# A change to a kernel

A Trainium2 kernel in raw Bass. Each change is traced through the code before it is run; then its result is given, and at the end why.

## The inputs

The reference program's inputs, by name, type and shape:

~~~text
L0_attn_x: float32 [4, 512, 512]
L0_attn_wq_a: float32 [128, 512]
L0_attn_q_a_ln_w: float32 [128]
L0_attn_wq_b: float32 [4096, 128]
L0_attn_wkv_a: float32 [96, 512]
L0_attn_kv_a_ln_w: float32 [32]
L0_attn_wkv_b: float32 [6144, 32]
L0_attn_wo: float32 [512, 4096]
L0_ffn_w_gate: float32 [1376, 512]
L0_ffn_w_up: float32 [1376, 512]
L0_ffn_w_down: float32 [512, 1376]
L0_c: float32 [4, 512]
L0_wmod: float32 [512, 3072]
~~~

## The kernel

This version passes the check below. Parts that the changes do not touch are left out, as marked.

~~~python
from contextlib import ExitStack
import concourse.bass as bass
from concourse import mybir
F32 = mybir.dt.float32
F32R = mybir.dt.float32r
I32 = mybir.dt.int32
BF16 = mybir.dt.bfloat16
ALU = mybir.AluOpType
ACT = mybir.ActivationFunctionType
AX = mybir.AxisListType
P = 128
B, S, D = 4, 512, 512
H, NOPE, ROPE, VD, KVR, QR = 32, 64, 64, 128, 32, 128
HALF = ROPE // 2
I = 1376
TC = S // P
KC = D // P
IC = (I + P - 1) // P
HG = 4
G = H // HG
QD = KVR + ROPE
QW = HG * QD
QA = QR + KVR + ROPE
TRI = P * TC * (TC + 1) // 2
ONE = 1
NEG = -3.0e38
EPS_LN, EPS_RMS, EPS_BIT = 1e-5, 1e-6, 1e-5
MSCALE = 0.1 * 4.852030263919617 + 1.0
SCALE = (NOPE + ROPE) ** -0.5 * MSCALE * MSCALE
SC_ORDER = [3, 2, 0, 1]
SC_BANK = {3: (0, 0), 2: (1, 0), 0: (1, 384), 1: (0, 0)}
# ... lines 32 to 38 stand in the diff
def adaln_block(nc, x, wa, wqn, wkn, wqp, wv, wo, wg, wu, wd, qln, kvln, cT, wmod, cos, sin2, out, mod_dram):
    top = [(nc.sbuf_base + 31) // 32 * 32]
    def place(name, shape, dt=F32, at=None):
        size = 2 if dt is BF16 else 4
        for n in shape[1:]:
            size *= n
        off = top[0] if at is None else at
        t = nc.alloc_sbuf_tensor_at(name, list(shape), dt, offset=off)
        end = (off + size + 31) // 32 * 32
        assert end <= nc.sbuf_usable_end, name
        if at is None:
            top[0] = end
        return t, end
    ident, _ = place("ident", (P, P))
    ones, _ = place("ones", (P, P))
    mask, _ = place("mask", (P, S))
    cos_sb, _ = place("cos_sb", (P, TC, HALF))
    sin_sb, _ = place("sin_sb", (P, TC, 2, HALF))
    junk, e = place("junk", (P, IC * D // 4 // 2), at=top[0])
    below, _ = place("below", (P, 2, KC * I // 4), at=e)
    g_sb, _ = place("g_sb", (P, G, D))
    wq_sb, _ = place("wq_sb", (P, G * QW))
    wa_sb, _ = place("wa_sb", (P, KC, QA))
    kvln_sb, _ = place("kvln_sb", (P, KVR))
    qln_sb, _ = place("qln_sb", (P, 1))
    gate_raw, _ = place("gate_raw", (P, KC, I), at=top[0])
    gate_w, _ = place("gate_w", (P, KC, I), F32R)
    up_raw, _ = place("up_raw", (P, KC, I), at=top[0])
    up_w, _ = place("up_w", (P, KC, I), F32R)
    down_raw, _ = place("down_raw", (P, IC, D), at=top[0])
    down_w, _ = place("down_w", (P, IC, D), F32R)
    bit, _ = place("bit", (P, 32))
    mod_all, _ = place("mod_all", (P, 4, KC, B))
# ... lines 72 to 84 stand in the diff
    small_c, _ = place("small_c", (P, 96))
    shared = top[0]
    q_hi, e = place("q_hi", (P, 2, S), F32R, at=shared)
    q_lo, e = place("q_lo", (P, 2, S), F32R, at=e)
    rot, e = place("rot", (P, 2, 2, 2, HG, HALF), at=e)
    rb, e = place("rb", (P, 2, TC, HG, KVR), at=e)
    pr, e = place("pr", (P, 2, TRI), at=e)
    pts, e = place("pts", (P, HG, TRI), at=e)
    rsb, e = place("rsb", (P, S), at=e)
    qs, e = place("qs", (P, 2, TC, HG, QD), at=e)
    stat, e = place("stat", (P, 64), at=e)
    wo_g, e = place("wo_g", (P, HG, D), at=e)
    wv_g, e = place("wv_g", (P, HG, KVR), at=e)
    below_p, e = place("below_p", (P, 2, IC * D // H), BF16, at=e)
    xn, e = place("xn", (P, TC, D), at=shared)
    h2, e = place("h2", (P, KC, S), at=e)
    xn_a, hT = xn, h2
    stage, _ = place("stage", (P, 2, KC, 2 * D), at=e)
    h2_hi, e = place("h2_hi", (P, KC, S), F32R, at=e)
    h2_lo, e = place("h2_lo", (P, KC, S), F32R, at=e)
    gcopy, e = place("gcopy", (P, 2, S), at=e)
    inter, e = place("inter", (P, 2, S), at=e)
    i_hi, e = place("i_hi", (P, 2, S), F32R, at=e)
    i_lo, e = place("i_lo", (P, 2, S), F32R, at=e)
    qa_sb, e = place("qa_sb", (P, TC, QA), at=e)
    qtok, e = place("qtok", (P, TC, QR), at=e)
    scr, e = place("scr", (P, TC, QR), at=e)
    krot, e = place("krot", (P, 2, TC, 2, HALF), at=e)
    mrow, _ = place("mrow", (B, 6, D), at=e)
    c_t, ce_t, cs_t = small_c[:, 0:16], small_c[:, 16:32], small_c[:, 32:48]
    ctx = ExitStack()
    ps = ctx.enter_context(nc.psum_tensor("ps", [P, 8, 512], F32))
    def sem(name):
        return ctx.enter_context(nc.semaphore(name))
    su_w = [sem(f"su_w{i}") for i in range(3)]
    su_stage = [sem(f"su_stage{i}") for i in range(2)]
# ... lines 121 to 133 left out
    su_wqps = sem("su_wqps")
# ... lines 135 to 142 left out
    su_bit = sem("su_bit")
    su_tern = sem("su_tern")
# ... lines 145 to 147 left out
    x_in = sem("x_in")
    ga_in = sem("ga_in")
    gb_in = sem("gb_in")
    moda_done = sem("moda_done")
    modc_done = sem("modc_done")
    x2_done = sem("x2_done")
    yp_done = sem("yp_done")
# ... lines 155 to 168 left out
    qnT_done = sem("qnT_done")
    kh_done = sem("kh_done")
    kl_done = sem("kl_done")
# ... lines 172 to 202 left out
    from_one = [x2_done, y_done, yp_done, y_out, s_done, av_done, pts_act, pts_dve, rsb_done, qg_abs, qg_rot, qh_done,
                ql_done, s_red, ut_done, q_tr, in_done, gw_used, g_done, below_done, tern_done]
    def alone(eng):
        eng.sem_inc(waits_passed, 1)
    x_v = x.rearrange("b (t p) d -> b p t d", p=P)
    out_v = out.rearrange("b (t p) d -> b p t d", p=P)
    N_CHAIN_A, N_CHAIN_C = 50, 48
    def rsqrt(dve, link, linked, y, v, a, t, eps):
        link(dve.tensor_scalar(a, v, eps, None, ALU.add))
# ... lines 212 to 214 left out
        link(dve.tensor_scalar(y.bitcast(I32), t.bitcast(I32), -1.0, float(0x5f3759df), ALU.mult, ALU.add))
        linked()
        for _ in range(3):
# ... lines 218 to 221 left out
            link(dve.scalar_tensor_tensor(y, t, 1.5, y, ALU.add, ALU.mult))
            linked()
    def linker(eng, chain, base):
# ... lines 225 to 228 left out
        def linked():
            eng.wait_ge(chain, base + n[0])
        return n, link, linked
    def pe_rows(pe, bb, half, pair):
        pe.wait_ge(xa_done, (bb + 1) * TC)
        for k in range(2 * half, 2 * half + 2):
            for t in range(TC):
                m = pe.transpose(ps[:, pair + k % 2, t * P:(t + 1) * P], xn_a[:, t, k * P:(k + 1) * P], ident[:])
            m.then_inc(tra_done, 1)
# ... lines 238 to 252 left out
    def act_rows(act, bb, half, pair):
        if half == 0:
            act.wait_ge(moda_done, bb + 1)
        for k in range(2 * half, 2 * half + 2):
            act.wait_ge(tra_done, bb * KC + k + 1)
            act.activation(hT[:, k, :], ps[:, pair + k % 2, :], ACT.Identity, bias=mod_a[:, 0, k:k + 1],
                           scale=mod_a[:, 1, k:k + 1]).then_inc(hT_done, 1)
# ... lines 260 to 264 left out
    def act_latents_t(act, bb, pair):
        act.wait_ge(lat_tr, bb * 2 + 1)
        act.activation(qnT[:], ps[:, pair, :], ACT.Copy, scale=qln_sb[:, 0:1]).then_inc(qnT_done, 1)
        act.wait_ge(lat_tr, bb * 2 + 2)
        act.activation(k_hi[0:QD, :], ps[0:QD, pair + 1, :], ACT.Copy).then_inc(kh_done, 1)
# ... lines 270 to 277 stand in the diff
        def root():
            linked()
            alone(dve)
            for t in range(TC):
                link(dve.bn_aggr(small_a[:, 24 + 2 * t:26 + 2 * t], small_a[:, 6 * t:6 * t + 6]))
            linked()
            rsqrt(dve, link, linked, small_a[:, 32:36], mv[:, :, 1], small_a[:, 64:68], small_a[:, 72:76], EPS_LN)
        def rows():
            for t in range(TC):
                dve.tensor_scalar(xn_a[:, t, :], x_sb[:, t, :], small_a[:, 24 + 2 * t:25 + 2 * t],
                                  small_a[:, 32 + t:33 + t], ALU.subtract, ALU.mult).then_inc(xa_done, 1)
        def norms():
            dve.wait_ge(qa_done, bb + 1)
            for t in range(TC):
                link(dve.tensor_tensor_reduce(scr[:, t, :], qa_sb[:, t, 0:QR], qa_sb[:, t, 0:QR], 1.0 / QR, 0.0,
                                              ALU.mult, ALU.add, small_a[:, 40 + t:41 + t]))
                link(dve.tensor_tensor_reduce(krot[:, 0, t, 0, :], qa_sb[:, t, QR:QR + KVR],
                                              qa_sb[:, t, QR:QR + KVR], 1.0 / KVR, 0.0,
                                              ALU.mult, ALU.add, small_a[:, 44 + t:45 + t]))
            linked()
            rsqrt(dve, link, linked, small_a[:, 48:56], small_a[:, 40:48], small_a[:, 64:72], small_a[:, 72:80],
                  EPS_RMS)
        def latents():
            for t in range(TC):
                link(dve.tensor_scalar(qtok[:, t, :], qa_sb[:, t, 0:QR], small_a[:, 48 + t:49 + t], None, ALU.mult))
                link(dve.scalar_tensor_tensor(kt_sb[:, t, 0:KVR], qa_sb[:, t, QR:QR + KVR],
                                              small_a[:, 52 + t:53 + t], kvln_sb[:], ALU.mult, ALU.mult))
            xk = qa_sb[:, :, QR + KVR:QA].rearrange("p t (e j) -> p t e j", e=2)
            link(dve.tensor_tensor(krot[:, 0], xk, cos_sb[:].unsqueeze(2).broadcast_to((P, TC, 2, HALF)), ALU.mult))
            link(dve.tensor_tensor(krot[:, 1], xk, sin_sb[:], ALU.mult))
            linked()
            dve.tensor_tensor(kt_sb[:, :, KVR:KVR + HALF], krot[:, 0, :, 0], krot[:, 1, :, 1],
                              ALU.add).then_inc(tok_done, 1)
# ... lines 311 to 317 stand in the diff
                          ALU.subtract).then_inc(kl_done, 1)
    with nc.Block() as block:
        @block.sync
        def _(sp):
            for s_ in from_one:
# ... lines 323 to 334 stand in the diff
            sp.dma_start(cos_sb[:], cos.rearrange("(t p) j -> p t j", p=P)).then_inc(su_const, 16)
# ... lines 336 to 341 stand in the diff
            sp.dma_start(down_raw[:, 0:IC - 1, :],
                         wd[0:(IC - 1) * P, :].rearrange("(k p) n -> p k n", p=P)).then_inc(su_w[2], 16)
            sp.dma_start(down_raw[0:rows_of(IC - 1), IC - 1, :], wd[(IC - 1) * P:, :]).then_inc(su_w[2], 16)
            sp.wait_ge(su_gate, 4)
# ... lines 346 to 351 stand in the diff
        def _(pool):
            pool.memset(ident[:], 0.0).then_inc(su_id, 1)
            pool.memset(ones[:], 1.0).then_inc(su_id, 1)
            pool.memset(mask[:], 0.0).then_inc(su_id, 1)
            pool.memset(down_raw[:, IC - 1, :], 0.0).then_inc(su_pad, 1)
            pool.wait_ge(su_id, 3)
            pool.affine_select(out=ident[:], in_=ident[:], compare_op=ALU.not_equal, fill=1.0, base=0,
                               pattern=[[-1, P]], channel_multiplier=1).then_inc(su_id, 1)
            pool.affine_select(out=mask[:], in_=mask[:], compare_op=ALU.is_ge, fill=NEG, base=S - P,
                               pattern=[[-1, S]], channel_multiplier=1).then_inc(su_id, 1)
        @block.scalar
        def _(act):
            act.wait_ge(su_c, 16)
            act.activation(ce_t, c_t, ACT.Exp, scale=-1.0).then_inc(su_exp, 1)
            def sums(n, raw, need):
                act.wait_ge(su_w[n], need)
                flat = raw[:].rearrange("p a b -> p (a b)")
                q = flat.shape[1] // 4
                for i in range(4):
                    if 4 * n + i >= 1:
# ... lines 372 to 391 stand in the diff
                pe.wait_ge(su_stage[i % 2], 16 * (i // 2 + 1))
                for n in range(2):
                    if 2 * i + n >= 2:
                        pe.wait_ge(su_modsb, 2 * i + n - 1)
                    for k in range(KC):
                        m = pe.matmul(ps[0:B, n, :], cs_t[:, k * B:(k + 1) * B], stage[:, i % 2, k, n * D:(n + 1) * D],
                                      start=(k == 0), stop=(k == KC - 1))
# ... lines 399 to 411 stand in the diff
                for k in range(KC):
                    i = (n * KC + k) * B
# ... lines 414 to 438 stand in the diff
            dve.tensor_scalar(ce_t, ce_t, 1.0, None, ALU.add).then_inc(su_silu, 1)
            dve.wait_ge(su_silu, 1)
            dve.reciprocal(cs_t, ce_t).then_inc(su_silu, 1)
            dve.wait_ge(su_silu, 2)
            dve.tensor_tensor(cs_t, cs_t, c_t, ALU.mult).then_inc(su_silu, 1)
            def modulation(i):
                dve.wait_ge(su_modps, i + 1)
# ... lines 446 to 452 stand in the diff
                dve.wait_ge(su_bit, n * 5 + 2)
                dve.tensor_scalar(bit[:, 18 + n:19 + n], bit[:, 15 + n:16 + n], EPS_BIT, 0.5, ALU.add,
                                  ALU.mult).then_inc(su_bit, 1)
                if n == 0:
                    dve.tensor_copy(bit[:, 24:25], bit[:, 15:16]).then_inc(su_bit, 1)
                else:
                    dve.tensor_tensor(bit[:, 24 + n:25 + n], bit[:, 23 + n:24 + n], bit[:, 15 + n:16 + n],
                                      ALU.mult).then_inc(su_bit, 1)
                dve.wait_ge(su_bit, n * 5 + 3)
                dve.tensor_scalar(bit[:, 21 + n:22 + n], bit[:, 18 + n:19 + n], -1.0, None, ALU.mult).then_inc(su_bit, 1)
            def ternary_gate():
                rf, wf = (a[:].rearrange("p a b -> p (a b)") for a in (gate_raw, gate_w))
                q = rf.shape[1] // 4
                for i in range(4):
                    sl = slice(i * q, (i + 1) * q)
                    if i >= 2:
                        dve.wait_ge(su_tern, 2 * i - 2)
                    dve.tensor_scalar(below[:, i % 2, :], rf[:, sl], bit[:, 21:22], None, ALU.is_lt).then_inc(su_tern, 1)
# ... lines 471 to 492 stand in the diff
            dve.wait_ge(su_gate, 1)
            dve.tensor_scalar(gates, gates, 0.0, 2.0, ALU.is_ge, ALU.mult).then_inc(su_gate, 1)
            dve.wait_ge(su_gate, 2)
# ... lines 496 to 507 stand in the diff
    def low(eng, b, t):
        eng.wait_ge(h2hi_done, b * TC + t + 1)
        cols = slice(t * P, (t + 1) * P)
        eng.tensor_tensor(h2_lo[:, :, cols], h2[:, :, cols], h2_hi[:, :, cols].bitcast(F32),
                          ALU.subtract).then_inc(h2lo_done, 1)
    def steps(eng, b, step):
        with eng.Fori(0, H // 8 - 1) as it:
            for j in range(8):
                step(b * H + it * 8, b * G + it * 2, it * 2, j, False)
        it = H // 8 - 1
        for j in range(8):
            step(b * H + it * 8, b * G + it * 2, it * 2, j, True)
    def batches(eng, batch):
        batch(0, True, True)
        with eng.Fori(1, B - 1) as b:
            batch(b, True, False)
        batch(B - 1, False, False)
    START = [("Q", 0), ("Q", 1), ("Q", 2), ("X", 0), ("Q", 3), ("S", 0)]
# ... lines 526 to 533 stand in the diff
    with nc.Block() as block:
        @block.sync
        def _(sp):
            def batch(b, with_next, first):
                if first:
                    with sp.Fori(0, G) as g:
                        sp.wait_ge(gw_used, ONE + g)
                        alone(sp)
                        sp.dma_start(wo_g[:], wo[:, bass.ds(g * HG, HG), :]).then_inc(gw_in, 16)
                        sp.dma_start(wv_g[:], wv[:, bass.ds(g * HG, HG), :]).then_inc(gw_in, 16)
                if with_next:
                    sp.wait_ge(x2_done, ONE + (b + 1) * TC)
                    alone(sp)
                    sp.dma_start(x_sb[:], x_v[b + 1]).then_inc(x_in, 16)
                    sp.dma_start(ga_sb[:], mod_dram[b + 1, 2 * D:3 * D].partition_broadcast(P)).then_inc(ga_in, 16)
                for t in range(TC):
                    sp.wait_ge(y_done, ONE + b * TC + t + 1)
                    alone(sp)
                    sp.dma_start(out_v[b, :, t, :], ut_sb[:, t, 0:D]).then_inc(y_out, 16)
                if with_next:
# ... lines 554 to 557 left out
        def _(pool):
            def rotate(pb, p, G_par, tc, first):
                pool.wait_ge(qg_rot, ONE + (pb + p + 1) * 2)
                if not first:
# ... lines 562 to 564 left out
                pool.tensor_tensor(o[:, :, KVR:KVR + HALF], r[:, 0, 0], r[:, 1, 1], ALU.add).then_inc(qs_done, 1)
                pool.tensor_tensor(o[:, :, KVR + HALF:QD], r[:, 0, 1], r[:, 1, 0], ALU.add).then_inc(qs_done, 1)
            def batch(b, with_next, first):
                def step(ub, gb, gl, j, last):
                    pool.wait_ge(rs_done, ub + j + 1)
                    alone(pool)
                    pool.tensor_copy(rb[:, j // 4, :, j % 4, :],
                                     stat[:, 32 + 4 * (j % 4):36 + 4 * (j % 4)].unsqueeze(2).broadcast_to((P, TC, KVR))
# ... lines 573 to 579 left out
                if with_next:
                    for p in range(7):
                        rotate((b + 1) * H, p, p // 4, p % 4, p < 4)
                for t in range(TC):
                    pool.wait_ge(yp_done, ONE + b * TC + t + 1)
                    pool.tensor_tensor(ut_sb[:, t, 0:D], ut_sb[:, t, D:2 * D], ut_sb[:, t, 0:D],
                                       ALU.add).then_inc(y_done, 1)
# ... lines 587 to 590 left out
        def _(act):
            def q_abs(ub, p, first, bank=7):
                act.wait_ge(qg_rot, ONE + (ub + p + 1) * 2)
                if not first:
                    act.wait_ge(q_tr, ONE + ub + 4 * (p // 4 - 1))
                act.activation(qs[:, (p // 4) % 2, p % 4, :, 0:KVR],
                               ps[:, bank, 0:HG * KVR].rearrange("p (h c) -> p h c", h=HG), ACT.Copy).then_inc(qg_abs, 1)
            def q_high(ub, v, bank=5):
# ... lines 599 to 601 left out
                act.activation(q_hi[0:QD, v % 2, :], ps[0:QD, bank, :], ACT.Copy).then_inc(qh_done, 1)
            def exps(ub, x_):
                act.wait_ge(negm, ub + x_ + 1)
                for i, qc in enumerate(SC_ORDER):
                    n = (qc + 1) * P
                    pp = pr[:, x_ % 2, P_OFF[qc]:P_OFF[qc] + n]
                    m = act.activation(pp, pp, ACT.Exp, bias=stat[:, 8 + 4 * (x_ % 2) + qc:9 + 4 * (x_ % 2) + qc],
                                       scale=SCALE, accum_out=stat[:, 16 + 4 * (x_ % 4) + qc:17 + 4 * (x_ % 4) + qc])
                m.then_inc(p_done, 1)
            def batch(b, with_next, first):
                exps(b * H, 0)
                q_high(b * H, 2)
                def step(ub, gb, gl, j, last):
# ... lines 615 to 624 left out
                    if first and j % 4 == 1:
                        act.wait_ge(gw_used, ONE + gb + g + 1)
                        act.activation(g_sb[:, bass.ds(gl + g, 1), :], ps[:, 6:7, :], ACT.Copy).then_inc(g_done, 1)
# ... lines 628 to 643 left out
                for n, (kind, ic) in enumerate(ffn_order(with_next)):
                    pair = 4 + 2 * (n % 2)
                    if kind != "F":
# ... lines 647 to 657 left out
            def piece(bb, kind, i, pair):
                if kind == "R":
                    act_rows(act, bb, i, pair)
                elif kind == "L":
                    act_latents(act, bb, pair)
                elif kind == "T":
                    act_latents_t(act, bb, pair)
                elif kind == "Q":
                    for p in parts_of(i):
                        q_abs(bb * H, p, p < 4, pair + p % 2)
                elif kind == "X":
                    for v in range(2):
                        q_high(bb * H, v, pair + v)
            for n, (kind, i) in enumerate(START):
                piece(0, kind, i, 6 - 2 * (n % 2))
# ... lines 673 to 702 stand in the diff
                    n = (qc + 1) * P
                    o = ps[:, base + bank, off:off + n]
                    q = slice(qc * P, (qc + 1) * P)
                    pe.matmul(o, q_hi[0:QD, w % 2, q], k_hi[0:QD, 0:n], start=True, stop=False)
                    pe.matmul(o, q_hi[0:QD, w % 2, q], k_lo[0:QD, 0:n], start=False, stop=False)
                    pe.matmul(o, q_lo[0:QD, w % 2, q], k_hi[0:QD, 0:n], start=False, stop=True).then_inc(s_done, 1)
            def piece(bb, kind, i, pair):
                if kind == "R":
                    pe_rows(pe, bb, i, pair)
                elif kind == "L":
                    pe_latents(pe, bb, pair)
                elif kind == "T":
                    pe_latents_t(pe, bb, pair)
                elif kind == "Q":
                    if i == 0:
                        pe.wait_ge(qnT_done, bb + 1)
                    for p in parts_of(i):
                        q_gen(bb * H, p, 0, pair + p % 2)
                elif kind == "X":
                    for v in range(2):
                        q_transpose(bb * H, v, pair + v)
                elif kind == "S":
                    pe.wait_ge(kh_done, bb + 1)
                    pe.wait_ge(kl_done, bb + 1)
                    scores(bb * H, 0, SC_ORDER[:3], pair)
            def free(bb, kind, i):
                if kind == "F":
                    pe.wait_ge(in_done, ONE + (bb - 1) * IC + i + 1)
                elif kind == "R":
                    pe.wait_ge(hT_done, bb * KC + 2 * i + 2)
                elif kind == "L":
                    pe.wait_ge(qa_done, bb + 1)
                elif kind == "T":
                    pe.wait_ge(qnT_done, bb + 1)
                    pe.wait_ge(kl_done, bb + 1)
                elif kind == "Q":
                    pe.wait_ge(qg_abs, ONE + bb * H + parts_of(i)[-1] + 1)
                elif kind == "X":
                    pe.wait_ge(qh_done, ONE + bb * H + 2)
                    pe.wait_ge(ql_done, ONE + bb * H + 2)
            def batch(b, with_next, first):
                scores(b * H, 0, SC_ORDER[3:], 4)
                pe.wait_ge(in_done, ONE + b * IC)
                pe.wait_ge(qg_abs, ONE + b * H + 7)
# ... lines 747 to 754 stand in the diff
                                      start=(g == 0), stop=(g == G - 1))
                    if G - 1 in gs:
                        m.then_inc(op_done, 1)
                def step(ub, gb, gl, j, last):
# ... lines 759 to 762 left out
                    for kc in range(TC):
                        for qc in range(kc, TC):
                            off = T_OFF[kc] + (qc - kc) * P
                            m = pe.transpose(ps[:, 2 + off // 512, off % 512:off % 512 + P],
                                             pr[:, j % 2, P_OFF[qc] + kc * P:P_OFF[qc] + (kc + 1) * P], ident[:])
                    m.then_inc(pt_done, 1)
                    if not (last and j + 7 >= 8):
                        if j == 0:
                            pe.wait_ge(s_red, ONE + (ub + 2) * 4)
                        q_gen(ub, j + 7, gl)
                    if not (last and j + 2 >= 8):
                        scores(ub, j + 2, SC_ORDER[:3])
                    if not (last and j + 3 >= 8):
                        q_transpose(ub, j + 3)
                    if first and j % 4 == 1:
                        pe.wait_ge(gw_in, (gb + g + 1) * 32)
                        pe.wait_ge(ut_done, ONE + gb + g)
                        for h in range(HG):
                            m = pe.matmul(ps[h * KVR:(h + 1) * KVR, 6, :], wv_g[:, h, :], wo_g[:, h, :],
                                          start=True, stop=True)
                        m.then_inc(gw_used, 1)
                    if j % 4 == 3:
                        if first:
# ... lines 786 to 788 left out
                        for qc in range(TC):
                            m = pe.transpose(ps[:, 6, qc * P:(qc + 1) * P],
                                             rb[:, g, qc].rearrange("p h c -> p (h c)"), ident[:])
                        m.then_inc(r_done, 1)
                    if not (last and j + 2 >= 8):
                        scores(ub, j + 2, SC_ORDER[3:])
                    if last and j == 6:
                        pe.wait_ge(s_red, ONE + (ub + H // 4) * 4)
                        pe.wait_ge(g_done, ONE + G)
                        pe.wait_ge(ut_done, ONE + gb + 1)
                        out_rows(0, range(G - 1))
                    if last and j == 7:
                        out_rows(1, range(G - 1))
                    if j % 4 == 3:
# ... lines 803 to 805 left out
                        for kc in range(TC):
                            for h in range(HG):
                                m = pe.matmul(ps[h * KVR:(h + 1) * KVR, 6, kc * P:], kt_sb[:, kc, 0:KVR],
# ... lines 809 to 812 left out
                def rows_t(t):
                    pe.wait_ge(xc_done, b * TC + t + 1)
                    for k in range(KC):
                        m = pe.transpose(ps[:, ROW_BANK[t], k * P:(k + 1) * P], xn[:, t, k * P:(k + 1) * P], ident[:])
                    m.then_inc(trc_done, 1)
                out_rows(2, range(2))
                pe.wait_ge(ut_done, ONE + (b + 1) * G)
# ... lines 820 to 828 stand in the diff
                        for k in range(KC):
                            for i, a in enumerate((h2_hi, h2_lo)):
                                m = pe.matmul(ps[0:M, bank, cols], w[:, k, ic * P:ic * P + M], a[:, k, cols],
                                              start=(k == 0 and i == 0), stop=(k == KC - 1 and i == 1))
                        if cols.stop == S:
                            m.then_inc(s_, 1)
                pe.wait_ge(tern_done, ONE + 2 * H)
                pe.wait_ge(h2hi_done, b * TC + 2)
# ... lines 837 to 843 stand in the diff
                def down(ic):
                    M = rows_of(ic)
                    pe.wait_ge(ihi_done, b * IC + ic + 1)
                    pe.wait_ge(ilo_done, b * IC + ic + 1)
# ... lines 848 to 855 left out
                order = ffn_order(with_next)
                for n, (kind, ic) in enumerate(order):
# ... lines 858 to 862 left out
                    if kind != "F":
# ... lines 864 to 868 left out
                if with_next:
# ... lines 870 to 877 left out
        def _(dve):
            def q_rot(ub, p, bank=7):
# ... lines 880 to 882 left out
                xq = ps[:, bank, HG * KVR:QW].rearrange("p (e h j) -> p e h j", e=2, h=HG)
# ... lines 884 to 888 left out
                                  sin_sb[:, tc].unsqueeze(2).broadcast_to((P, 2, HG, HALF)),
                                  ALU.mult).then_inc(qg_rot, 1)
            def q_low(ub, v, bank=5):
# ... lines 892 to 898 stand in the diff
                    if i != 2:
# ... lines 900 to 907 stand in the diff
                if w >= 2:
                    dve.wait_ge(p_done, ub + w - 1)
# ... lines 910 to 916 stand in the diff
                    dve.wait_ge(pt_done, ub + j + 1)
                    dve.wait_ge(av_done, ONE + gb + g)
                    dve.tensor_copy(pts[:, j % 4, ACT_COLS:TRI], ps[:, 4, 0:TRI - ACT_COLS]).then_inc(pts_dve, 1)
# ... lines 920 to 923 left out
                    if not (last and j + 2 >= 8):
                        maxes(ub, j + 2)
                    if not (last and j + 3 >= 8):
                        q_low(ub, j + 3)
                    if j % 4 == 3:
# ... lines 929 to 931 left out
                        dve.tensor_tensor(ut_sb[:, :, bass.ds((gl + g) * P, P)],
                                          ps[:, 6, :].rearrange("p (t n) -> p t n", t=TC),
                                          rsb[:].rearrange("p (t n) -> p t n", t=TC), ALU.mult).then_inc(ut_done, 1)
                    if first:
# ... lines 936 to 938 left out
                        for n, raw, w in ((1, up_raw, up_w), (2, down_raw, down_w)):
                            q = raw[:].shape[1] * raw[:].shape[2] // H
                            parts.append((n, q) + tuple(a[:].rearrange("p a b -> p (a b)")[:, bass.ds(u * q, q)]
                                                        for a in (raw, w)))
                        for n, q, raw, w in parts:
                            dve.tensor_scalar(below_p[:, n - 1, 0:q], raw, bit[:, 21 + n:22 + n], None,
                                              ALU.is_lt).then_inc(below_done, 1)
                        for n, q, raw, w in parts:
                            dve.wait_ge(below_done, ONE + u * 2 + n)
                            dve.scalar_tensor_tensor(w, raw, bit[:, 18 + n:19 + n], below_p[:, n - 1, 0:q], ALU.is_gt,
# ... lines 949 to 951 left out
                dve.tensor_copy(mod_c[:], mod_all[:, 2:4, :, b]).then_inc(modc_done, 1)
                dve.wait_ge(ga_in, (b + 1) * 16)
                for ts in ((0, 1), (2,), (3,)):
# ... lines 955 to 959 left out
                    for t in ts:
                        dve.tensor_tensor(ut_sb[:, t, 0:D], ut_sb[:, t, 0:D], x_sb[:, t, :],
                                          ALU.add).then_inc(x2_done, 1)
# ... lines 963 to 966 left out
                    alone(dve)
# ... lines 968 to 973 left out
                    for i, t in enumerate(ts):
                        dve.tensor_scalar(xn[:, t, :], ut_sb[:, t, 0:D], small_c[:, 12 + 2 * i:13 + 2 * i],
                                          small_c[:, 16 + i:17 + i], ALU.subtract, ALU.mult).then_inc(xc_done, 1)
# ... lines 977 to 985 stand in the diff
                        continue
                    if kind != "F":
                        piece(b + 1, kind, ic, pair)
                        continue
# ... lines 990 to 1002 left out
                    if with_next and ic in DVE_AFTER:
                        for i in DVE_AFTER[ic]:
                            pieces[i]()
                if with_next:
                    piece(b + 1, "S", 0, pair)
                dve.wait_ge(gb_in, (b + 1) * 16)
                for t in range(TC):
                    dve.wait_ge(dn_done, b * TC + t + 1)
                    dve.scalar_tensor_tensor(ut_sb[:, t, D:2 * D], ps[:, t, :], bit[:, 26:27], gb_sb[:], ALU.mult,
                                             ALU.mult).then_inc(yp_done, 1)
                assert n_c[0] == N_CHAIN_C, n_c[0]
            def piece(bb, kind, i, pair):
                if kind == "T":
                    dve_key_low(dve, bb, pair)
                elif kind == "Q":
                    for p in parts_of(i):
                        q_rot(bb * H, p, pair + p % 2)
                elif kind == "X":
                    for v in range(2):
                        q_low(bb * H, v, pair + v)
                elif kind == "S":
                    maxes(bb * H, 0, pair)
# ... lines 1025 to 1028 left out
def rope_tables():
    import math
    import numpy as np
    base, factor, orig = 10000.0, 128.0, 1024
    def corr_dim(r):
        return ROPE * math.log(orig / (r * 2 * math.pi)) / (2 * math.log(base))
# ... lines 1035 to 1039 left out
    extra = 1.0 / base ** (np.arange(0, ROPE, 2, dtype=np.float32) / ROPE)
# ... lines 1041 to 1044 left out
def kernel(L0_attn_x, L0_attn_wq_a, L0_attn_q_a_ln_w, L0_attn_wq_b, L0_attn_wkv_a, L0_attn_kv_a_ln_w, L0_attn_wkv_b,
# ... lines 1046 to 1050 left out
    wq = np.asarray(L0_attn_wq_b).reshape(H, NOPE + ROPE, QR)
    wkv = np.asarray(L0_attn_wkv_b).reshape(H, NOPE + VD, KVR)
    kv_a = np.asarray(L0_attn_wkv_a)
    wa = con(np.concatenate([np.asarray(L0_attn_wq_a), kv_a[:KVR], kv_a[KVR::2], kv_a[KVR + 1::2]], 0).T)
    pe = wq[:, NOPE:].reshape(G, HG, HALF, 2, QR)
    cos, sin2 = rope_tables()
    arrays = {
        "x": con(L0_attn_x),
        "wa": wa,
        "wqn": con(wq[:, :NOPE].transpose(1, 0, 2)),
        "wkn": con(wkv[:, :NOPE].transpose(1, 0, 2)),
        "wqp": con(pe.transpose(4, 0, 3, 1, 2).reshape(QR, G, 2, HG * HALF)),
        "wv": con(wkv[:, NOPE:].transpose(1, 0, 2)),
        "wo": con(np.asarray(L0_attn_wo).reshape(D, H, VD).transpose(2, 1, 0)),
        "wg": con(np.asarray(L0_ffn_w_gate).T),
        "wu": con(np.asarray(L0_ffn_w_up).T),
        "wd": con(np.asarray(L0_ffn_w_down).T),
        "qln": con(np.asarray(L0_attn_q_a_ln_w).reshape(QR, 1)),
        "kvln": con(L0_attn_kv_a_ln_w),
        "cT": con(np.asarray(L0_c).T.reshape(KC, P, B).transpose(1, 0, 2).reshape(P, KC * B)),
# ... lines 1071 to 1081 left out
~~~

## The check

Each version is built for the chip and then run in the instruction-level simulator with its race detector on. The run must end, and the outputs must be finite and agree with the reference within bounds. A version can fail by a data race, a semaphore race, a deadlock, NaN or inf, wrong values, a read of memory that it has not written, or a refusal by the build. The simulator fills memory that was never written with NaN and refuses most reads of bytes that still belong to an earlier tile.

## Change 1, to the kernel above

~~~diff
--- before.py
+++ after.py
@@ -32,7 +32,7 @@
 P_OFF = {3: 0, 2: 512, 0: 896, 1: 1024}
 T_OFF = {0: 0, 1: 512, 3: 896, 2: 1024}
 ACT_COLS = 1024
-DVE_AFTER = {0: (2,), 4: (3, 4)}
+DVE_AFTER = {1: (0, 1), 2: (2, 3), 5: (4,), 6: (5,)}
 ROW_BANK = (4, 5, 0, 1)
 def rows_of(ic):
     return min(P, I - ic * P)
@@ -72,13 +72,13 @@
     x_sb, _ = place("x_sb", (P, TC, D))
     wqn_t, _ = place("wqn_t", (NOPE, H, QR), at=top[0])
     ut_sb, _ = place("ut_sb", (P, TC, 2 * D))
+    wkn_t, _ = place("wkn_t", (NOPE, H, KVR), at=top[0])
     ga_sb, _ = place("ga_sb", (P, D))
     gb_sb, _ = place("gb_sb", (P, D))
     mod_a, _ = place("mod_a", (P, 2, KC))
     mod_c, _ = place("mod_c", (P, 2, KC))
     qnT, _ = place("qnT", (P, S))
     kt_sb, _ = place("kt_sb", (P, TC, QD))
-    wkn_t, _ = place("wkn_t", (NOPE, H, KVR), at=top[0])
     k_hi, _ = place("k_hi", (P, S), F32R)
     k_lo, _ = place("k_lo", (P, S), F32R)
     small_a, _ = place("small_a", (P, 96))
@@ -270,8 +270,9 @@
     def dve_projections(dve, bb):
         n, link, linked = linker(dve, chain_a, bb * N_CHAIN_A)
         mv = small_a[:, 24:32].rearrange("p (t e) -> p t e", e=2)
+        def modulation():
+            dve.tensor_copy(mod_a[:], mod_all[:, 0:2, :, bb]).then_inc(moda_done, 1)
         def statistics():
-            dve.tensor_copy(mod_a[:], mod_all[:, 0:2, :, bb]).then_inc(moda_done, 1)
             dve.wait_ge(x_in, (bb + 1) * 16)
             for t in range(TC):
                 link(dve.bn_stats(small_a[:, 6 * t:6 * t + 6], x_sb[:, t, :]))
@@ -311,7 +312,7 @@
             dve.tensor_tensor(kt_sb[:, :, KVR + HALF:QD], krot[:, 0, :, 1], krot[:, 1, :, 0],
                               ALU.add).then_inc(tok_done, 1)
             assert n[0] == N_CHAIN_A, n[0]
-        return [statistics, root, rows, norms, latents]
+        return [modulation, statistics, root, rows, norms, latents]
     def dve_key_low(dve, bb, pair):
         dve.wait_ge(kh_done, bb + 1)
         dve.tensor_tensor(k_lo[0:QD, :], ps[0:QD, pair + 1, :], k_hi[0:QD, :].bitcast(F32),
@@ -323,12 +324,11 @@
                 sp.sem_inc(s_, ONE)
             sp.dma_start(c_t, cT).then_inc(su_c, 16)
             wmod_v = wmod.rearrange("(k p) n -> p k n", p=P)
-            for i in range(2):
-                sp.dma_start(stage[:, i % 2], wmod_v[:, :, i * 1024:(i + 1) * 1024]).then_inc(su_stage[i % 2], 16)
-            sp.dma_start(gate_raw[:], wg.rearrange("(k p) n -> p k n", p=P)).then_inc(su_w[0], 16)
+            sp.dma_start(stage[:, 0], wmod_v[:, :, 0:1024]).then_inc(su_stage[0], 16)
+            sp.dma_start(x_sb[:], x_v[0]).then_inc(x_in, 16)
+            sp.dma_start(stage[:, 1], wmod_v[:, :, 1024:2048]).then_inc(su_stage[1], 16)
             sp.wait_ge(su_modps, 2)
             sp.dma_start(stage[:, 0], wmod_v[:, :, 2048:3072]).then_inc(su_stage[0], 16)
-            sp.dma_start(x_sb[:], x_v[0]).then_inc(x_in, 16)
             sp.dma_start(wqn_t[:], wqn).then_inc(su_qk, 16)
             sp.dma_start(wkn_t[:], wkn).then_inc(su_qk, 16)
             sp.dma_start(wa_sb[:], wa.rearrange("(k p) n -> p k n", p=P)).then_inc(su_wa, 16)
@@ -336,6 +336,7 @@
             sp.dma_start(sin_sb[:], sin2.rearrange("(t p) e j -> p t e j", p=P)).then_inc(su_const, 16)
             sp.dma_start(qln_sb[:], qln).then_inc(su_const, 16)
             sp.dma_start(kvln_sb[:], kvln.partition_broadcast(P)).then_inc(su_const, 16)
+            sp.dma_start(gate_raw[:], wg.rearrange("(k p) n -> p k n", p=P)).then_inc(su_w[0], 16)
             sp.dma_start(up_raw[:], wu.rearrange("(k p) n -> p k n", p=P)).then_inc(su_w[1], 16)
             sp.dma_start(wq_sb[:].rearrange("p (g a n) -> p g a n", g=G, a=3)[:, :, 1:3, :], wqp).then_inc(su_wqp, 16)
             sp.wait_ge(su_pad, 1)
@@ -346,6 +347,7 @@
             sp.dma_start(mod_dram, mrow[:]).then_inc(su_gst, 16)
             sp.wait_ge(su_gst, 16)
             sp.wait_ge(su_wqp, 16)
+            sp.wait_ge(su_wqps, 2)
             sp.dma_start(ga_sb[:], mod_dram[0, 2 * D:3 * D].partition_broadcast(P)).then_inc(ga_in, 16)
             sp.dma_start(gb_sb[:], mod_dram[0, 5 * D:6 * D].partition_broadcast(P)).then_inc(gb_in, 16)
         @block.gpsimd
@@ -372,20 +374,20 @@
                         act.wait_ge(su_sum, 4 * n + i)
                     act.activation(junk[:].bitcast(BF16)[:, 0:q], flat[:, i * q:(i + 1) * q], ACT.Abs,
                                    accum_out=bit[:, 4 * n + i:4 * n + i + 1]).then_inc(su_sum, 1)
-            sums(0, gate_raw, 16)
             def queries(i):
                 act.wait_ge(su_wqps, i + 1)
                 act.activation(wq_sb[:].rearrange("p (g a n) -> p g a n", g=G, a=3)[:, 4 * i:4 * i + 4, 0, :],
                                ps[:, 3 - i, :].rearrange("p (g n) -> p g n", g=4), ACT.Copy).then_inc(su_wqsb, 1)
-            queries(0)
             act_rows(act, 0, 0, 4)
             act_rows(act, 0, 1, 6)
-            sums(1, up_raw, 16)
             act_latents(act, 0, 4)
-            sums(2, down_raw, 32)
-            queries(1)
+            queries(0)
+            sums(0, gate_raw, 16)
             act.wait_ge(su_const, 64)
             act_latents_t(act, 0, 6)
+            queries(1)
+            sums(1, up_raw, 16)
+            sums(2, down_raw, 32)
         @block.tensor
         def _(pe):
             def modulation(i):
@@ -399,13 +401,14 @@
                     m.then_inc(su_modps, 1)
             def weight_sum(n):
                 pe.wait_ge(su_sum, 4 * n + 4)
-                pe.matmul(ps[:, 7, n * 4:n * 4 + 4], ones[:], bit[:, 4 * n:4 * n + 4], start=True,
+                pe.matmul(ps[:, 0, n * 4:n * 4 + 4], ones[:], bit[:, 4 * n:4 * n + 4], start=True,
                           stop=True).then_inc(su_sumps, 1)
             pe.wait_ge(su_silu, 3)
             modulation(0)
             modulation(1)
             pe.wait_ge(su_id, 5)
-            weight_sum(0)
+            pe_rows(pe, 0, 0, 4)
+            pe_rows(pe, 0, 1, 6)
             modulation(2)
             pe.wait_ge(su_modsb, 6)
             for n, a in enumerate((0, 1, 3, 4)):
@@ -414,25 +417,24 @@
                     m = pe.transpose(ps[:, 2, i:i + B], mrow[:, a, k * P:(k + 1) * P], ident[0:B, 0:B])
             m.then_inc(su_mt, 1)
             def queries(i):
-                for h in range(i * H // 2, (i + 1) * H // 2):
-                    m = pe.matmul(ps[:, 3 - i, (h % 16) * KVR:(h % 16 + 1) * KVR], wqn_t[:, h, :], wkn_t[:, h, :],
-                                  start=True, stop=True)
-                m.then_inc(su_wqps, 1)
+                for h in range(i * H // 4, (i + 1) * H // 4):
+                    m = pe.matmul(ps[:, 3 - h // 16, (h % 16) * KVR:(h % 16 + 1) * KVR], wqn_t[:, h, :],
+                                  wkn_t[:, h, :], start=True, stop=True)
+                if i % 2 == 1:
+                    m.then_inc(su_wqps, 1)
             pe.wait_ge(su_qk, 32)
             queries(0)
-            pe_rows(pe, 0, 0, 4)
-            pe.wait_ge(su_bit, 3)
-            pe_rows(pe, 0, 1, 6)
             pe.wait_ge(su_wa, 16)
             pe_latents(pe, 0, 4)
+            queries(1)
             pe.wait_ge(su_modall, 1)
-            queries(1)
-            weight_sum(1)
-            pe.wait_ge(su_bit, 6)
+            queries(2)
             pe_latents_t(pe, 0, 6)
-            pe.wait_ge(qnT_done, 1)
-            pe.wait_ge(kl_done, 1)
-            weight_sum(2)
+            queries(3)
+            for n in range(3):
+                if n >= 1:
+                    pe.wait_ge(su_bit, 5 * n - 4)
+                weight_sum(n)
         @block.vector
         def _(dve):
             dve.wait_ge(su_exp, 1)
@@ -446,7 +448,7 @@
                 dve.tensor_copy(mrow[:, i, :], ps[0:B, i % 2, :]).then_inc(su_modsb, 1)
             def thresholds(n):
                 dve.wait_ge(su_sumps, n + 1)
-                dve.tensor_reduce(bit[:, 12 + n:13 + n], ps[:, 7, n * 4:n * 4 + 4], AX.X, ALU.add).then_inc(su_bit, 1)
+                dve.tensor_reduce(bit[:, 12 + n:13 + n], ps[:, 0, n * 4:n * 4 + 4], AX.X, ALU.add).then_inc(su_bit, 1)
                 dve.wait_ge(su_bit, n * 5 + 1)
                 dve.tensor_scalar(bit[:, 15 + n:16 + n], bit[:, 12 + n:13 + n], 1.0 / (I * D), None,
                                   ALU.mult).then_inc(su_bit, 1)
@@ -471,22 +473,19 @@
                     dve.wait_ge(su_tern, 2 * i + 1)
                     dve.scalar_tensor_tensor(wf[:, sl], rf[:, sl], bit[:, 18:19], below[:, i % 2, :],
                                              ALU.is_gt, ALU.subtract).then_inc(su_tern, 1)
-            for i in range(4):
+            shifts, statistics, root, rows, norms, latents = dve_projections(dve, 0)
+            statistics()
+            root()
+            rows()
+            for i in range(6):
                 modulation(i)
-            thresholds(0)
-            dve.wait_ge(su_bit, 5)
-            modulation(4)
-            modulation(5)
             dve.wait_ge(su_mt, 1)
             dve.tensor_copy(mod_all[:].rearrange("p a k b -> p (a k b)"), ps[:, 2, 0:4 * KC * B]).then_inc(su_modall, 1)
             dve.wait_ge(su_modall, 1)
             scales = mod_all[:].rearrange("p (e f) k b -> p e f (k b)", f=2)[:, :, 1, :]
             dve.tensor_scalar(scales, scales, 1.0, None, ALU.add).then_inc(su_modall, 1)
             dve.wait_ge(su_modall, 2)
-            statistics, root, rows, norms, latents = dve_projections(dve, 0)
-            statistics()
-            root()
-            rows()
+            shifts()
             gates = mrow[:].rearrange("b (e f) n -> b e f n", e=2)[:, :, 2, :]
             size = mrow[:].rearrange("b (e f) n -> b e f n", e=2)[:, :, 0, :]
             dve.scalar_tensor_tensor(size, gates, -1.0, gates, ALU.mult, ALU.max).then_inc(su_gate, 1)
@@ -496,12 +495,13 @@
             dve.tensor_scalar(gates, gates, -1.0, None, ALU.add).then_inc(su_gate, 1)
             dve.wait_ge(su_gate, 3)
             dve.scalar_tensor_tensor(gates, size, 0.25, gates, ALU.max, ALU.mult).then_inc(su_gate, 1)
-            ternary_gate()
             norms()
-            thresholds(1)
             dve.wait_ge(su_const, 64)
             latents()
             dve_key_low(dve, 0, 6)
+            thresholds(0)
+            ternary_gate()
+            thresholds(1)
             thresholds(2)
             dve.wait_ge(su_bit, 15)
             dve.wait_ge(su_tern, 8)
@@ -526,8 +526,8 @@
     def ffn_order(with_next):
         if not with_next:
             return [("F", ic) for ic in range(IC)]
-        return [("F", 0), ("F", 1), ("R", 0), ("R", 1), ("F", 2), ("F", 3), ("L", 0), ("F", 4), ("F", 5), ("F", 6),
-                ("T", 0), ("F", 7), ("Q", 0), ("Q", 1), ("F", 8), ("X", 0), ("Q", 2), ("F", 9), ("Q", 3), ("F", 10),
+        return [("F", 0), ("F", 1), ("F", 2), ("F", 3), ("R", 0), ("R", 1), ("F", 4), ("L", 0), ("F", 5), ("F", 6),
+                ("F", 7), ("T", 0), ("F", 8), ("Q", 0), ("Q", 1), ("F", 9), ("X", 0), ("Q", 2), ("F", 10), ("Q", 3),
                 ("S", 0)]
     def parts_of(i):
         return range(2 * i, min(2 * i + 2, 7))
@@ -673,30 +673,32 @@
             batches(act, batch)
         @block.tensor
         def _(pe):
-            def q_gen(ub, p, gl, bank=7):
-                if bank == 7:
+            def q_gen(ub, p, gl, bank=None):
+                if bank is None:
+                    bank = 7
                     pe.wait_ge(qg_abs, ONE + ub + p)
                     pe.wait_ge(qg_rot, ONE + (ub + p) * 2)
                 tc = p % 4
                 w = wq_sb[:, bass.ds((gl + p // 4) * QW, QW)]
                 pe.matmul(ps[:, bank, 0:QW], qnT[:, tc * P:(tc + 1) * P], w, start=True,
                           stop=True).then_inc(qg_done, 1)
-            def q_transpose(ub, v, bank=5):
+            def q_transpose(ub, v, bank=None):
                 pe.wait_ge(qs_done, (ub + 4 * (v // 4) + 4) * 2)
                 pe.wait_ge(qg_abs, ONE + ub + 4 * (v // 4) + 4)
-                if bank == 5:
+                if bank is None:
+                    bank = 5
                     pe.wait_ge(qh_done, ONE + ub + v)
                     pe.wait_ge(ql_done, ONE + ub + v)
                 for tc in range(TC):
                     m = pe.transpose(ps[0:QD, bank, tc * P:(tc + 1) * P], qs[:, (v // 4) % 2, tc, v % 4, :], ident[:])
                 m.then_inc(q_tr, 1)
-            def scores(ub, w, chunks, base=0):
+            def scores(ub, w, chunks, base=0, again=True):
                 if 3 in chunks:
                     pe.wait_ge(qh_done, ONE + ub + w + 1)
                     pe.wait_ge(ql_done, ONE + ub + w + 1)
                     if base == 0:
                         pe.wait_ge(s_red, ONE + (ub + w) * 4)
-                else:
+                elif again:
                     pe.wait_ge(s_red, ONE + (ub + w) * 4 + 1)
                 for qc in chunks:
                     bank, off = SC_BANK[qc]
@@ -747,8 +749,11 @@
                 scores(b * H, 1, SC_ORDER[:3], 6)
                 pe.wait_ge(s_red, ONE + (b * H + 1) * 4)
                 q_transpose(b * H, 2)
-                scores(b * H, 1, SC_ORDER[3:], 6)
+                if not first:
+                    pe.wait_ge(yp_done, ONE + (b - 1) * TC + 1)
+                scores(b * H, 1, SC_ORDER[3:], 0, False)
                 pe.wait_ge(yp_done, ONE + b * TC)
+                alone(pe)
                 def out_rows(t, gs):
                     for g in gs:
                         m = pe.matmul(ps[:, t, :], ut_sb[:, t, g * P:(g + 1) * P], g_sb[:, g, :],
@@ -820,9 +825,11 @@
                 out_rows(0, [G - 1])
                 out_rows(1, [G - 1])
                 out_rows(2, range(2, G))
+                out_rows(3, range(G // 2))
                 rows_t(0)
-                out_rows(3, range(G))
                 rows_t(1)
+                out_rows(3, range(G // 2, G))
+                rows_t(2)
                 def gate_up(ic, pair, cols):
                     M = rows_of(ic)
                     for w, bank, s_ in ((gate_w, pair, gate_ps), (up_w, pair + 1, up_ps)):
@@ -837,7 +844,6 @@
                 pe.wait_ge(h2lo_done, b * TC + 2)
                 gate_up(0, 4, slice(0, S // 2))
                 gate_up(1, 6, slice(0, S // 2))
-                rows_t(2)
                 rows_t(3)
                 pe.wait_ge(h2hi_done, (b + 1) * TC)
                 pe.wait_ge(h2lo_done, (b + 1) * TC)
@@ -892,7 +898,7 @@
                 dve.wait_ge(qh_done, ONE + ub + v + 1)
                 dve.tensor_tensor(q_lo[0:QD, v % 2, :], ps[0:QD, bank, :], q_hi[0:QD, v % 2, :].bitcast(F32),
                                   ALU.subtract).then_inc(ql_done, 1)
-            def maxes(ub, w, base=0):
+            def maxes(ub, w, base=0, last_at=None):
                 if w >= 2:
                     dve.wait_ge(pt_done, ub + w - 1)
                 for i, qc in enumerate(SC_ORDER):
@@ -900,8 +906,11 @@
                         dve.wait_ge(s_done, ONE + (ub + w) * 4 + (1, 3, 3, 4)[i])
                         alone(dve)
                     bank, off = SC_BANK[qc]
+                    bank += base
+                    if i == 3 and last_at is not None:
+                        bank, off = last_at
                     n = (qc + 1) * P
-                    dve.tensor_tensor_reduce(pr[:, w % 2, P_OFF[qc]:P_OFF[qc] + n], ps[:, base + bank, off:off + n],
+                    dve.tensor_tensor_reduce(pr[:, w % 2, P_OFF[qc]:P_OFF[qc] + n], ps[:, bank, off:off + n],
                                              mask[:, S - n:S], 1.0, NEG, ALU.add, ALU.max,
                                              stat[:, 4 * (w % 2) + qc:4 * (w % 2) + qc + 1]).then_inc(s_red, 1)
                 dve.wait_ge(s_red, ONE + (ub + w + 1) * 4)
@@ -910,7 +919,7 @@
                 dve.tensor_scalar(stat[:, 8 + 4 * (w % 2):12 + 4 * (w % 2)], stat[:, 4 * (w % 2):4 + 4 * (w % 2)],
                                   -SCALE, None, ALU.mult).then_inc(negm, 1)
             def batch(b, with_next, first):
-                maxes(b * H, 1, 6)
+                maxes(b * H, 1, 6, (0, 0))
                 q_low(b * H, 2)
                 def step(ub, gb, gl, j, last):
                     g = j // 4
@@ -977,9 +986,6 @@
                 dve.wait_ge(h2lo_done, b * TC + 3)
                 low(dve, b, 3)
                 pieces = dve_projections(dve, b + 1) if with_next else []
-                if with_next:
-                    pieces[0]()
-                    pieces[1]()
                 for n, (kind, ic) in enumerate(ffn_order(with_next)):
                     pair = 4 + 2 * (n % 2)
                     if kind == "S":
~~~

### Trace

1. Hunks in order.
- `DVE_AFTER` gets six piece indices.
- `wkn_t` moves from over `k_hi`/`k_lo` to over `ga_sb`/`gb_sb`.
- `dve_projections` splits off `modulation` (the `mod_a` copy, `moda_done`) and returns six pieces.
- SP: `x_sb` loads early, `gate_raw` late, and `su_wqps` 2 is waited before `ga_sb`.
- ACT setup: `sums` and `queries` are reordered.
- PE setup: `weight_sum` goes to bank 0, rows come early, `queries` runs in quarters, and waits on `su_bit` 3, `qnT_done` and `kl_done` go.
- DVE setup: statistics, root and rows come first; thresholds come last.
- `ffn_order` is permuted.
- `q_gen` and `q_transpose` take `bank=None`; `scores` gets `again`.
- Batch head: chunk 1 of head 1 goes to bank 0, with a `yp_done` wait and `alone(pe)`.
- `out_rows(3)` is split and `rows_t(2)` comes earlier.
- `maxes` gets `last_at`; the two early pieces are dropped before the FFN loop.

2. `wkn_t` takes 32*32*4 = 4096 bytes; `ga_sb` and `gb_sb` take 2048 each, an exact cover. Can the gate DMAs overwrite weights still being read? `queries(1)` and `queries(3)` each increment `su_wqps`, and matmuls complete in program order per the Trainium skill's tensor engine page. Count 2 therefore follows h = 31. SP's `sp.wait_ge(su_wqps, 2)` closes it. `k_hi` and `k_lo` no longer alias anything in setup.

3. Early `x_sb` and `xn_a`. `stage` starts after `xn` and `h2`, 16384 bytes past `shared`, and is 32768 bytes long, ending where `i_lo` ends. So `rows()` into `xn` and `act_rows` into `h2` miss it, and `qa_sb` through `mrow` begin at or beyond its end. The third stage load reuses slot 0 after `su_modps` 2, which is both halves of `modulation(0)`. PE asks `su_stage[0]` for 32. Correct.

4. Setup PSUM banks.
- Bank 0: its last modulation value is index 4, and PE has passed `su_modsb` 6 before any `weight_sum`.
- `weight_sum(1)` waits `su_bit` 5-4 = 1, the reduce of threshold 0. `weight_sum(2)` waits 6; with five increments per threshold, that is the reduce of threshold 1. No PE write meets the DVE read of bank 0.
- Banks 4..7: rows write 4,5 then 6,7. With the sum out of bank 7, the dropped `su_bit` waits protect nothing there. The body of `pe_latents` is left out; its neighbours on these banks keep their order.
- Banks 3 and 2: h 0..15 go to bank 3 and h 16..31 to bank 2. Bank 2 held the modulation transposes; `pe.wait_ge(su_modall, 1)` stands before `queries(2)`. ACT reads bank 3 at `su_wqps` 1 and bank 2 at 2.

5. Does setup deadlock?
- DVE waits `x_in` 16, which SP issues with no wait before it. Rows give `xa_done` 4.
- PE index 2 waits `su_modsb` 1, which DVE gives after rows; PE reaches `pe_rows` with `xa_done` complete. Index 4 waits `su_modsb` 3, index 5 waits 4.
- DVE gets `su_mt`, then `shifts()` after `su_modall` 2 gives `moda_done`, so ACT runs the rows and then the latents.
- ACT `queries(0)` needs PE `queries(1)`, which follows `pe_latents` with no wait between. `sums(0)` needs only its DMA.
- `norms` takes `qa_done`, `latents` feeds `pe_latents_t`, and `dve_key_low` gets `kh_done`. `thresholds(0)` gets `su_sumps` 1 after `queries(3)`. ACT `queries(1)` gets `su_wqps` 2.
- `down_raw` waits only on `su_pad` and SP's earlier `su_modps` 2. No cycle.

6. Do the buffers and counters of reordered setup hold? `size` overwrites `mrow` rows 0 and 3 after `su_mt`, when the transposes have read them. `junk` (2816 bytes) and `below` (11008) sit side by side inside the 16384 bytes of `g_sb`, so ACT's later sums and DVE's ternary pass do not meet. `modulation` has no `link`, so the assertion of 50 links keeps its count.

7. FFN order: 21 entries, `S` at n = 20, pair 4, as the head's `scores(b * H, 0, SC_ORDER[3:], 4)` needs. R0 n=4, R1 5, L0 7, T0 11, Q0 13, Q1 14, X0 16, Q2 17, Q3 19.
- DVE runs rows after F2 and PE reaches R0 after F3; norms come after F5, with L0 before F5; latents come after F6, with T0 after F7. Every producer precedes its consumer.
- The placement of `down` in the PE loop is left out. A slot wait of F2 on `down(0)` would be met if it lags by at most two.

8. WAR in the FFN: `rows()` writes `xn`, which `rows_t(3)` read. DVE has already passed `low(dve, b, 3)`, which waits `h2hi_done` (b+1)*TC, derived from that transpose. `act_rows` writes `h2` after `tra_done`, hence after `low`, and DVE had waited `h2lo_done` b*TC+3 for the others. `qs` (49152..61440) overlaps `qa_sb`, `qtok` and `krot`, but Q0 waits `qnT_done` and the `qs` writers wait `qg_rot`, which DVE gives after `latents`. `pr` slot 0 overlaps `h2_hi`; DVE writes it at S, after F10's results.

9. `bank=None`: pieces at bank 7 or 5 lose the extra wait. Is the bank free? Q0 at pair 6 follows T0, and `free` "T" waits `qnT_done` and `kl_done`. Q2 follows F9; Q3 (bank 6) follows Q2; X0 (4,5) follows Q1 by `qg_abs`; S follows F10 by `in_done`. The call of `free` is left out, in START as well. In START, though, S writes bank 5 after X0, and the dropped clause never waited for the reads of X0's v = 1, so freeing cannot have rested on that clause. Step calls with no bank keep both waits.

10. Head of a batch. Banks 6 and 7 were last used by Q3 (p = 6) and Q2; `qg_abs` b*H+7 covers both, and `q_abs` itself waits `qg_rot`, so DVE's read is covered. Head 1 chunk 1 now goes to bank 0, columns 0..255. For b = 1, PE waits `yp_done` ONE+1, the DVE read of `ps[:, 0, :]` of batch 0; for b = 3, ONE+9. For b = 0, bank 0's last reader is in the earlier Block. Could that wait cycle? `yp` t=0 needs `dn_done`, issued earlier on PE, and the S piece's fourth chunk, issued at the head's first line. It does not. DVE reads it through `maxes(b * H, 1, 6, (0, 0))` after `s_done` +4. The next bank 0 write, head 2 chunk 3, waits `s_red` (ub+2)*4, all of head 1. `again=False` is sound since bank 0 is not chunk 3's bank here.

11. `out_rows(3)`: G = 8, so g 0..3 then 4..7; only g=0 starts and only g=7 stops and increments `op_done`. The transposes between go to banks 4 and 5, so bank 3's bits stay. `rows_t(1)` waits `xc_done` +2, group (0,1), whose `op_done` came earlier. `rows_t(2)` waits +3, after t=2's `op_done`, and writes bank 0 after DVE read it. Bank 3's transposes were copied before the last AV, and `ut_done` (b+1)*G is passed. DVE's lines 955-959 are left out; the printed groups show t=3 on its own, so no wait of group (2,) on t=3 is visible.

12. Weighing: the riskiest new access is the bank 0 write of head 1's last chunk, closed by `pe.wait_ge(yp_done, ONE + (b - 1) * TC + 1)` before it and `s_red` after it. The next is `wkn_t` over the gate buffers, closed by `su_wqps` 2. No printed line leads to a fault; what remains is in the omitted `free` and `down` lines. The forecast is a pass.

Verdict before the run: it passes the check (chance of passing: 83 in 100).

### Result

The version failed with a data race.

~~~text
RaceCondition: Single-core race (core 0)
READ(bit_67) without proper synchronization with prior op WRITE(bit_67) which is DVE instruction #86, but this READ is only synchronized with DVE instructions through #84.
Prior Instruction I-492 : DVE TensorScalarPtr wait:S[su_bit]>=3 out=[dt.float32@bit_67_set+21:[[32, 128], [1, 1]]] in=[dt.float32@bit_67_set+18:[[32, 128], [1, 1]], -1] op0=AluOpType.mult reverse0=False op1=AluOpType.bypass reverse1=False apply_transpose=False is_tensor_scalar_addr=False is_scalar_tensor_tensor=False is_tensor_tensor_scan=False negate_second_output=False  update:S[su_bit]++1
Current Instruction I-493 : DVE TensorScalarPtr out=[dt.float32@below_55_set:[[2752, 128], [1, 1376]]] in=[dt.float32@gate_raw_61_set:[[5504, 128], [1, 1376]], dt.float32@bit_67_set+21:[[32, 128], [1, 1]]] op0=AluOpType.is_lt reverse0=False op1=AluOpType.bypass reverse1=False apply_transpose=False is_tensor_scalar_addr=False is_scalar_tensor_tensor=False is_tensor_tensor_scan=False negate_second_output=False  update:S[su_tern]++1
~~~

## Trying a fix

The message says that I-493, the first `is_lt` of `ternary_gate` with `bit[:, 21:22]` as its scalar, reads `bit` while I-492 (DVE #86), the last write of `thresholds(0)`, may be unfinished; DVE work is ordered for it only through #84. `thresholds(0)` raises `su_bit` five times: reduce 1, mean 2, column 18 at 3, column 24 at 4, column 21 at 5. Its last wait is for 3. Before the change, `dve.wait_ge(su_bit, 5)` followed the call; the change removed that line with the block around it and placed `ternary_gate()` directly after `thresholds(0)`. Engine order does not finish a write before the next instruction's read. This repair supplies a wait for 5 between the two calls. Placed there, it also covers `bit[:, 18:19]` and the read of column 24 by `thresholds(1)`. `thresholds(2)` waits for 12, and the final wait for 15 remains, so no other printed threshold read lacks one.

~~~diff
--- before.py
+++ after.py
@@ -501,4 +501,5 @@
             dve_key_low(dve, 0, 6)
             thresholds(0)
+            dve.wait_ge(su_bit, 5)
             ternary_gate()
             thresholds(1)
~~~

The wait counts all five increments of `thresholds(0)`, so columns 18, 21 and 24 are complete before `ternary_gate` starts. It cannot deadlock, since all five come from DVE instructions already issued, and it adds no increment or space. The remaining risk is a second fault hidden behind this early stop, in the reordered FFN, the head's use of bank 0 or the left-out slot and `waits_passed` lines. The printed orderings appear closed, so a pass is likely. Chance of passing: 83 in 100.

The patched version passed the check.

The pass confirms that the one added `dve.wait_ge(su_bit, 5)` closes the race and that no second fault stops the check; the patched version was not run on a chip. The patch cures the fault and keeps every line of the change. It gives up only the start of `ternary_gate()` before increments 4 and 5, which the reads of column 21 need anyway. The pass does not test the omitted lines one by one.

## Why change 1 failed

The deciding rule comes from the Trainium skill's page on VectorE perf modes: the DRAIN after each Vector instruction does not make a same-engine read after write safe. That page reports a `[P,1]` reduce result, used as the next instruction's scalar operand, read stale in every trial. Before the change, `dve.wait_ge(su_bit, 5)` protected this read. Here a `tensor_scalar` is the producer, so harm on a chip is likely, though not run.

The trace in hindsight. Step 1 went wrong first. It reduced the hunk to "thresholds come last" and never listed the removed `dve.wait_ge(su_bit, 5)`, which had stood between `thresholds(0)` and `modulation(4)`. Step 5 followed `thresholds(0)` only as far as its `su_sumps` wait. Step 6 examined `ternary_gate` only for where `junk` and `below` lie, and left out its scalar operand. Step 4 even counted "five increments per threshold" but used the count only for PE's waits.

The assumption left unchecked was that program order on the Vector engine carries `bit[:, 21:22]` into the next instruction. The tail's `dve.wait_ge(su_bit, 15)` comes after `ternary_gate()` and cannot cover it.

Step 12 then said falsely that no printed line leads to a fault and that what remained lay in the omitted `free` and `down` lines. The deleted wait, the last lines of `thresholds` and the first lines of `ternary_gate` are all printed, and the patched version passes with that wait restored in its new place.

To carry over. When a change moves calls on the Vector engine and deletes a wait that stood between them, list the deleted wait and compare the count that the write of each operand raises with the highest value waited for before that operand is first read, scalar operands included. Order on one queue does not make that read safe.
